# A change to a kernel

A Trainium2 kernel in raw Bass. Each change is traced through the code before it is run; then its result is given, and at the end why.

## The inputs

From the reference program:

~~~python
kernel_name = 'mk_adj_preln_d4_adj_r2_d3ab20'
~~~

The reference program's inputs, by name, type and shape:

~~~text
x: float32 [16, 512, 128]
adj: float32 [16, 512, 512]
nodemask: float32 [16, 512]
L0_gnn_W: float32 [128, 4, 32]
L0_gnn_a_src: float32 [4, 32]
L0_gnn_a_dst: float32 [4, 32]
L0_gnn_bias: float32 [128]
L1_gnn_W: float32 [7, 144, 128]
L1_gnn_W_edges: float32 [7, 16]
L1_gnn_b: float32 [512, 128]
L2_gnn_W: float32 [128, 128]
L2_gnn_b: float32 [128]
L3_gnn_gamma: float32 [128]
L3_gnn_beta: float32 [128]
L3_gnn_W_self: float32 [128, 128]
L3_gnn_W_neigh: float32 [128, 128]
~~~

## The kernel

This version passes the check below. Parts that the changes do not touch are left out, as marked.

~~~python
from contextlib import ExitStack
import concourse.bass as bass
from concourse import mybir
fp32 = mybir.dt.float32
bf16 = mybir.dt.bfloat16
ALU = mybir.AluOpType
ACT = mybir.ActivationFunctionType
AX = mybir.AxisListType
GRAPHS, N, F = 16, 512, 128
P = 128
T = N // P
HEADS = 4
# ... lines 13 to 17 left out
PARTS = 3
LN_EPS, DEG_EPS = 1e-5, 1e-8
SLOPE, SHIFT, EDGE = 0.2, 64.0, 0.5
ACT_SET = "natural_log_exp_and_others"
class Graph:
    def __init__(self, off, it=None):
        self.off, self.it, self.par = off, it, off % 2
# ... lines 25 to 29 left out
    def all(self, per):
        return self.th(per, per)
# ... lines 32 to 34 left out
    def has(self, n):
        return self.it is not None or self.off >= n
    def before(self, n):
        return Graph(self.off - n, self.it)
def of_graph(piece):
    return lambda g: None if g is None else piece(g)
def graph_kernel(nc, x, adj, nodemask, w0, a_src, a_dst, bias0, w1, w_edges, b1, w2, b2,
                 gamma, beta, w_self, w_neigh, out):
    ctx = ExitStack()
    with ctx:
        def sb(name, shape, dt=fp32):
            return ctx.enter_context(nc.sbuf_tensor(name, shape, dt))
        def sem(name):
            return ctx.enter_context(nc.semaphore(name))
        ident = sb("ident", [P, P])
# ... lines 50 to 52 left out
        w0c = sb("w0c", [P, F + 2 * HEADS])
        a_bc = sb("a_bc", [P, 2, F])
        wa_tmp = sb("wa_tmp", [P, 2, F])
        bias0_bc = sb("bias0_bc", [P, F])
        b2_bc = sb("b2_bc", [P, F])
        gamma_bc = sb("gamma_bc", [P, F])
        beta_bc = sb("beta_bc", [P, F])
        b1_sb = sb("b1_sb", [P, T, F])
        w1_sb = sb("w1_sb", [P, RELS, F])
        w1_edge = sb("w1_edge", [REL, RELS, F])
        edge_t = sb("edge_t", [REL, RELS])
        c_row = sb("c_row", [1, RELS, F])
        c_left = sb("c_left", [1, RELS * F])
        c_parts = sb("c_parts", [1, PARTS, RELS * F], bf16)
        c_rows = sb("c_rows", [P, RELS * F], bf16)
        ident_b = sb("ident_b", [P, P], bf16)
# ... lines 69 to 76 stand in the diff
        adj_tr = [sb(f"adj_tr{i}", [P, T, N]) for i in range(2)]
        x_in = [sb(f"x_in{i}", [P, T, F]) for i in range(2)]
        x1 = [sb(f"x1_{i}", [P, T, F]) for i in range(2)]
        y_out = sb("y_out", [P, T, F])
        sums = [sb(f"sums{i}", [P, 2, T]) for i in range(2)]
        deg = [sb(f"deg{i}", [P, 3, T]) for i in range(2)]
        zero_deg = [sb(f"zero_deg{i}", [P, 2, T]) for i in range(2)]
        deg_pow = [sb(f"deg_pow{i}", [P, 3, T]) for i in range(2)]
        scales = [sb(f"scales{i}", [P, 4, T]) for i in range(2)]
        sum_left = sb("sum_left", [P, 2, T])
        sum_cols = [sb(f"sum_cols{i}", [P, T, P], bf16) for i in range(2)]
        junk = sb("junk", [P, T, N], bf16)
        xb = [sb(f"xb{i}", [P, T, F]) for i in range(2)]
        st0 = sb("st0", [P, T, 6])
        mv0 = sb("mv0", [P, T, 2])
        ve0 = sb("ve0", [P, T])
# ... lines 93 to 95 left out
        h0t = sb("h0t", [P, N])
        mask = sb("mask", [P, T, N], bf16)
        nmask = sb("nmask", [P, T, N], bf16)
# ... lines 99 to 109 left out
        parts = [sb(f"part{i}", [P, T, HEADS, VAL], bf16) for i in range(PARTS)]
        pos = [sb(f"pos{i}", [P, T, N], bf16) for i in range(2)]
# ... lines 112 to 116 left out
        att = sb("att", [P, T, F])
        xe = sb("xe", [P, T, F])
        xf = sb("xf", [P, T, F])
        stl = sb("stl", [P, T, 6])
        mvl = sb("mvl", [P, T, 2])
        vel = sb("vel", [P, T])
        rstdl = sb("rstdl", [P, T])
        gl = sb("gl", [P, T, F])
        h1 = sb("h1", [P, T, F])
        h1t = sb("h1t", [P, N])
        aht = sb("aht", [P, N])
        atht = sb("atht", [P, N])
        sum_rows = sb("sum_rows", [P, N], bf16)
        x1b = sb("x1b", [P, T, F])
        best = sb("best", [P, T, F])
# ... lines 132 to 140 stand in the diff
        ve4 = sb("ve4", [P, T])
# ... lines 142 to 150 stand in the diff
        lg = sb("lg", [P, T, F])
        sp = sb("sp", [P, T, F])
        early_t = [ctx.enter_context(nc.psum_tensor(f"early_t{i}", [P, N], fp32)) for i in range(2)]
        early_a = ctx.enter_context(nc.psum_tensor("early_a", [P, 2, 512], fp32))
        late_a = [ctx.enter_context(nc.psum_tensor(f"late_a{i}", [P, 2, 512], fp32)) for i in range(2)]
        bank = [late_a[0][:, 0, :], late_a[0][:, 1, :], late_a[1][:, 0, :], late_a[1][:, 1, :]]
        gate_dve = sem("gate_dve")
        s_const = sem("s_const")
        s_adj = [sem(f"s_adj{i}") for i in range(2)]
        s_x = [sem(f"s_x{i}") for i in range(2)]
        s_store = sem("s_store")
        s_pool = sem("s_pool")
# ... lines 163 to 168 stand in the diff
        edges = sem("edges")
        nedges = sem("nedges")
        deg_in = sem("deg_in")
        deg_out = sem("deg_out")
        deg_ok = sem("deg_ok")
        cols_ok = sem("cols_ok")
        xb_ok = sem("xb_ok")
        bn0 = sem("bn0")
        pow0 = sem("pow0")
        cen0 = sem("cen0")
        h0_ok = sem("h0_ok")
        h0t_ps = sem("h0t_ps")
        h0t_sb = sem("h0t_sb")
        proj_ps = sem("proj_ps")
        hv_ok = sem("hv_ok")
# ... lines 184 to 200 left out
        num_ok = sem("num_ok")
        mean_ps = sem("mean_ps")
        end0 = sem("end0")
        bnl = sem("bnl")
        powl = sem("powl")
        cenl = sem("cenl")
        hl = sem("hl")
        sums_ps = sem("sums_ps")
        sums_sb = sem("sums_sb")
        h1t_ps = sem("h1t_ps")
        h1t_sb = sem("h1t_sb")
        hw_ps = sem("hw_ps")
        best_ok = sem("best_ok")
        x1b_ok = sem("x1b_ok")
        x2_ok = sem("x2_ok")
# ... lines 216 to 237 stand in the diff
        y_ok = sem("y_ok")
        CONST_LOADS = 13 + RELS
        block = ctx.enter_context(nc.Block())
        def run_steps(eng, step):
            step(None, None, Graph(0))
            step(None, Graph(0), Graph(1))
            with eng.Fori(0, (GRAPHS - 2) // 2) as it:
                for u in range(2):
                    step(Graph(u, it), Graph(1 + u, it), Graph(2 + u, it))
            step(Graph(GRAPHS - 2), Graph(GRAPHS - 1), None)
            step(Graph(GRAPHS - 1), None, None)
        @block.sync
        def _(sync):
            def load(g):
                if g.has(2):
                    sync.wait_ge(h1t_ps, g.before(2).th(3, 3))
                sync.dma_start(adj_in[g.par][:, :, :], adj[bass.ts(g.number(), 1), :, :].rearrange(
                    "g (t p) m -> p (g t) m", p=P)).then_inc(s_adj[g.par], 16)
# ... lines 256 to 259 left out
                sync.dma_start(x_in[g.par][:, :, :], x[bass.ts(g.number(), 1), :, :].rearrange(
                    "g (t p) f -> p (g t) f", p=P)).then_inc(s_x[g.par], 16)
            def store(g):
                sync.wait_ge(y_ok, g.all(1))
# ... lines 264 to 275 left out
        def _(pool):
            nc.gpsimd.memset(ident[:], 0.0).then_inc(s_pool, 1)
            pool.wait_ge(s_pool, 1)
            nc.gpsimd.affine_select(out=ident[:], in_=ident[:], compare_op=ALU.not_equal, fill=1.0,
                                    base=0, pattern=[[-1, P]], channel_multiplier=1).then_inc(s_pool, 1)
            nc.gpsimd.memset(half_neg[:], -0.5).then_inc(s_pool, 1)
            pool.wait_ge(s_pool, 3)
            @of_graph
            def add_bias(g):
                pool.wait_ge(s_x[g.par], g.loaded())
                if g.has(2):
                    pool.wait_ge(end0, g.before(2).all(7))
                nc.gpsimd.tensor_tensor(xb[g.par][:], x_in[g.par][:], bias0_bc[:].unsqueeze(1).broadcast_to([P, T, F]),
                                        ALU.add).then_inc(xb_ok, 1)
# ... lines 290 to 294 left out
            def degrees(g):
                pool.wait_ge(deg_in, g.all(3))
                nc.gpsimd.tensor_tensor(deg_pow[g.par][:].rearrange("p a t -> p (a t)"),
                                        deg[g.par][:].rearrange("p a t -> p (a t)"),
                                        half_neg[:], ALU.pow).then_inc(deg_out, 1)
            @of_graph
            def values(g):
# ... lines 302 to 305 left out
                for k in range(2):
                    last = nc.gpsimd.tensor_tensor(
                        val[:, :, :, k * GRP:k * GRP + HF],
                        hv[:].rearrange("p t (h f) -> p t h f", h=HEADS),
                        val[:, :, :, k * GRP + HF:k * GRP + GRP].broadcast_to([P, T, HEADS, HF]), ALU.mult)
# ... lines 311 to 318 left out
            def add_b1(g):
# ... lines 320 to 322 left out
                nc.gpsimd.tensor_tensor(x1b[:], x1[g.par][:], b1_sb[:], ALU.add).then_inc(x1b_ok, 1)
# ... lines 324 to 330 left out
                degrees(n)
                rstd(3)(g)
                rstd(1)(n)
            run_steps(nc.gpsimd, step)
        @block.scalar
        def _(act):
            nc.scalar.preload_act_table_set(ACT_SET)
            small = [
                (w0c[:, 0:F], w0.rearrange("d h f -> d (h f)")),
                (a_bc[:, 0, :], a_src.rearrange("h f -> (h f)").partition_broadcast(P)),
                (a_bc[:, 1, :], a_dst.rearrange("h f -> (h f)").partition_broadcast(P)),
                (bias0_bc[:], bias0.partition_broadcast(P)),
                (b2_bc[:], b2.partition_broadcast(P)),
                (gamma_bc[:], gamma.partition_broadcast(P)),
                (beta_bc[:], beta.partition_broadcast(P)),
# ... lines 346 to 352 stand in the diff
            for dst, src in small:
                act.dma_start(dst, src).then_inc(s_const, 16)
            for n, r in enumerate(ORDER):
                act.dma_start(w1_sb[:, n, :], w1[r, 0:F, :]).then_inc(s_const, 16)
            act.dma_start(edge_t[:], w_edges.rearrange("r d -> d r"), allow_slow_non_contiguous=True).then_inc(s_rows, 16)
            act.wait_ge(s_setup, 8)
            for row in range(2 * PARTS + 1):
                lo, hi = ((2, 4), (0, 2), (4, 7))[row // PARTS]
                act.dma_start(c_rows[row * PARTS:(row + 1) * PARTS, lo * F:hi * F],
                              c_parts[0:1, :, lo * F:hi * F]).then_inc(s_rows, 16)
            def scaled(dst, src, scale, func=ACT.Copy):
                for t in range(T):
                    last = nc.scalar.activation(dst[:, t, :], src[:, t, :], func, scale=scale[:, t:t + 1])
                return last
            @of_graph
            def adjacency(g):
                for t in range(T):
                    act.wait_ge(adj_ps, g.th(t + 1, T))
                    if t == 0:
                        if g.has(2):
                            act.wait_ge(g3_ps, g.before(2).all(1))
# ... lines 374 to 377 left out
                    nc.scalar.activation(adj_tr[g.par][:, t, :], early_t[t % 2][:], ACT.Copy,
                                         accum_out=sums[g.par][:, 0, t:t + 1]).then_inc(adj_sb, 1)
            @of_graph
            def row_sums(g):
                act.wait_ge(s_adj[g.par], g.loaded())
                if g.has(1):
                    act.wait_ge(row_sum, g.before(1).all(1))
                for t in range(T):
                    last = nc.scalar.activation(junk[:, t, :], adj_in[g.par][:, t, :], ACT.Copy,
                                                accum_out=sums[g.par][:, 1, t:t + 1])
                last.then_inc(row_sum, 1)
            @of_graph
            def hidden0(g):
# ... lines 391 to 394 left out
                scaled(h0, g0, rstd0).then_inc(h0_ok, 1)
            @of_graph
            def h0_transposed(g):
# ... lines 398 to 400 left out
                nc.scalar.copy(h0t[:], early_t[0][:]).then_inc(h0t_sb, 1)
            @of_graph
            def projected(g):
# ... lines 404 to 408 left out
                nc.scalar.copy(hv[:].rearrange("p (a b) f -> p a b f", a=2),
# ... lines 410 to 418 left out
            def weights(g):
# ... lines 420 to 423 left out
                nc.scalar.activation(val[:, :, :, GRP + HF], s_rel[:], ACT.Exp, bias=shift_c[:, 0:1],
                                     scale=SLOPE).then_inc(b_ok, 1)
# ... lines 426 to 430 left out
            def part_hi(g):
# ... lines 432 to 434 left out
                nc.scalar.copy(parts[0][:], val[:]).then_inc(hi_ok, 1)
            @of_graph
            def part_mid(g):
                act.wait_ge(rest_ok, g.all(1))
                nc.scalar.copy(parts[1][:], rest[:]).then_inc(mid_ok, 1)
            @of_graph
            def sums_across(g):
# ... lines 442 to 444 left out
                nc.scalar.copy(sum_rows[:], bank[3].bitcast(bf16)[:, 0:N]).then_inc(sums_sb, 1)
            @of_graph
            def hidden1(g):
# ... lines 448 to 451 left out
                scaled(h1, gl, rstdl).then_inc(hl, 1)
            def operand(k, dst):
                @of_graph
                def piece(g):
                    act.wait_ge(h1t_ps, g.th(k + 1, 3))
                    nc.scalar.copy(dst[:], bank[k]).then_inc(h1t_sb, 1)
                return piece
            @of_graph
            def hidden2(g):
                act.wait_ge(powl, g.th(2, 3))
                act.wait_ge(cenl, g.th(2, 3))
                if g.has(1):
                    act.wait_ge(h2t_ps, g.before(1).all(1))
                scaled(h2, gl, rstdl).then_inc(hl, 1)
            @of_graph
            def h2_transposed(g):
                act.wait_ge(h2t_ps, g.all(1))
# ... lines 469 to 506 stand in the diff
                nc.scalar.activation(mag[:], pre[:], ACT.Abs).then_inc(soft, 1)
                act.wait_ge(soft, g.th(1, 3))
                nc.scalar.activation(ex[:], mag[:], ACT.Exp, scale=-1.0).then_inc(soft, 1)
                act.wait_ge(soft, g.th(2, 3))
                nc.scalar.activation(lg[:], ex[:], ACT.Ln, bias=1.0).then_inc(soft, 1)
            act.wait_ge(s_setup, 4)
            def step(p, g, n):
                adjacency(n)
                sums_across(g)
                operand(0, h1t)(g)
                hidden0(n)
                h0_transposed(n)
                operand(1, aht)(g)
                projected(n)
                weights(n)
                operand(2, atht)(g)
                no_edges(n)
                part_hi(n)
                part_mid(n)
                softplus(p)
                row_sums(n)
# ... lines 528 to 540 stand in the diff
            V = nc.vector
            V.memset(c_rows[:], 0.0)
            V.memset(shift_c[:], SHIFT)
            V.memset(mean_w[:], 1.0 / N)
            for i in range(2):
                V.memset(sum_cols[i][:, :, 7 * PARTS:P], 0.0)
                last = V.memset(sum_cols[i][:, :, 6 * PARTS:7 * PARTS], 1.0)
            last.then_inc(s_setup, 1)
# ... lines 549 to 555 stand in the diff
            dve.wait_ge(s_setup_pe, 1)
            V.tensor_copy(w2_t[:], early_t[0][:, 0:P])
            V.tensor_copy(mask_t[:].rearrange("p g t -> p (g t)"), early_t[0][:, P:P + GRAPHS * T])
            V.tensor_copy(c_row[:].rearrange("p r f -> p (r f)"),
                          early_a[0:1, :, :].rearrange("p a n -> p (a n)")[:, 0:RELS * F]).then_inc(s_setup, 1)
            dve.wait_ge(s_setup, 3)
            c_flat = c_row[:].rearrange("p r f -> p (r f)")
            V.tensor_copy(c_parts[:, 0, :], c_flat).then_inc(s_setup, 1)
            dve.wait_ge(s_setup, 4)
            V.tensor_tensor(c_left[:], c_flat, c_parts[:, 0, :], ALU.subtract).then_inc(s_setup, 1)
            dve.wait_ge(s_setup, 5)
            V.tensor_copy(c_parts[:, 1, :], c_left[:]).then_inc(s_setup, 1)
            dve.wait_ge(s_setup, 6)
            V.tensor_tensor(c_parts[:, 2, :], c_left[:], c_parts[:, 1, :], ALU.subtract).then_inc(s_setup, 1)
            V.tensor_copy(ident_b[:], ident[:]).then_inc(s_setup, 1)
            def norm(src, g, stats, mv, ve, cen, relu, bn, per, k, cen_sig):
# ... lines 572 to 580 left out
                V.tensor_scalar(ve[:], mv[:, :, 1], LN_EPS, None, ALU.add).then_inc(bn, 1)
                for t in range(T):
                    if relu:
                        last = V.tensor_scalar(cen[:, t, :], src[:, t, :], mv[:, t, 0:1], 0.0,
                                               ALU.subtract, ALU.max)
                    else:
                        last = V.tensor_scalar(cen[:, t, :], src[:, t, :], mv[:, t, 0:1], None,
                                               ALU.subtract)
                last.then_inc(cen_sig, 1)
            @of_graph
            def norm0(g):
                dve.wait_ge(s_x[g.par], g.loaded())
                if g.has(1):
                    dve.wait_ge(h0_ok, g.before(1).all(1))
                norm(x_in[g.par], g, st0, mv0, ve0, g0, True, bn0, 3, 0, cen0)
            @of_graph
            def edge_mask(g):
                dve.wait_ge(adj_sb, g.all(T))
                if g.has(1):
                    dve.wait_ge(nedges, g.before(1).all(1))
                if g.has(1):
                    dve.wait_ge(pos_ok, g.before(1).all(HEADS))
                V.tensor_scalar(mask[:], adj_tr[g.par][:], EDGE, None, ALU.is_gt).then_inc(edges, 1)
            @of_graph
# ... lines 605 to 611 stand in the diff
                V.tensor_scalar(deg[g.par][:, 0, :], sums[g.par][:, 1, :], 1.0, DEG_EPS, ALU.add, ALU.add
                                ).then_inc(deg_in, 1)
                dve.wait_ge(deg_in, g.th(2, 3))
                V.tensor_tensor(deg[g.par][:, 1:3, :], sums[g.par][:], zero_deg[g.par][:], ALU.add
                                ).then_inc(deg_in, 1)
                cols = sum_cols[g.par][:, :, 0:6 * PARTS].rearrange("p t (a i j) -> p a t i j", a=2, i=PARTS)
                thrice = [P, 2, T, PARTS]
                if g.has(2):
                    dve.wait_ge(sums_ps, g.before(2).all(1))
                V.tensor_copy(cols[:, :, :, 0, :], sums[g.par][:].unsqueeze(3).broadcast_to(thrice)).then_inc(cols_ok, 1)
                dve.wait_ge(cols_ok, g.th(1, 4))
                V.tensor_tensor(sum_left[:], sums[g.par][:], cols[:, :, :, 0, 0], ALU.subtract).then_inc(cols_ok, 1)
                dve.wait_ge(cols_ok, g.th(2, 4))
                V.tensor_copy(cols[:, :, :, 1, :], sum_left[:].unsqueeze(3).broadcast_to(thrice)).then_inc(cols_ok, 1)
                dve.wait_ge(cols_ok, g.th(3, 4))
                V.tensor_tensor(cols[:, :, :, 2, :], sum_left[:].unsqueeze(3).broadcast_to(thrice), cols[:, :, :, 1, :],
                                ALU.subtract).then_inc(cols_ok, 1)
            @of_graph
            def scores(g):
# ... lines 631 to 643 left out
                V.tensor_scalar(neg_s[:], sd[:, :, 0, :], -1.0, None, ALU.mult).then_inc(negs_ok, 1)
            @of_graph
            def node_scales(g):
                dve.wait_ge(deg_out, g.all(1))
                sc, dp, zd = scales[g.par], deg_pow[g.par], zero_deg[g.par]
                V.tensor_tensor(sc[:, 0, :], zd[:, 0, :], dp[:, 1, :], ALU.subtract)
                V.tensor_tensor(sc[:, 1, :], dp[:, 2, :], zd[:, 1, :], ALU.subtract)
                V.tensor_tensor(sc[:, 2, :], dp[:, 0, :],
                                mask_t[:, bass.ts(g.number(), 1), :].rearrange("p g t -> p (g t)"), ALU.mult
# ... lines 653 to 658 left out
            def weights(g):
                dve.wait_ge(smax_ps, g.all(1))
                top = early_a[:, 1, 0:HEADS].unsqueeze(1).broadcast_to([P, T, HEADS])
                V.tensor_tensor(s_rel[:], sd[:, :, 0, :], top, ALU.subtract)
                V.tensor_tensor(d_top[:], sd[:, :, 1, :], top, ALU.add).then_inc(rel_ok, 1)
                dve.wait_ge(rel_ok, g.th(1, 2))
                V.tensor_scalar(d_low[:], d_top[:], SLOPE - 1.0, 0.0, ALU.mult, ALU.min).then_inc(rel_ok, 1)
            @of_graph
            def part_rest(g):
# ... lines 668 to 670 left out
                V.tensor_tensor(rest[:], val[:], parts[0][:], ALU.subtract).then_inc(rest_ok, 1)
            @of_graph
            def part_lo(g):
# ... lines 674 to 676 left out
                V.tensor_tensor(parts[2][:], rest[:], parts[1][:], ALU.subtract).then_inc(lo_ok, 1)
            def head(h):
                @of_graph
                def piece(g):
# ... lines 681 to 687 left out
                    for t in range(T):
                        last = V.scalar_tensor_tensor(pos[h % 2][:, t, :], early_t[(h + 1) % 2][:],
                                                      neg_s[:, t, h:h + 1], mask[:, t, :],
                                                      ALU.is_gt, ALU.mult)
                    last.then_inc(pos_ok, 1)
                return piece
            def pair(g, q):
# ... lines 695 to 703 left out
                for a in range(2):
                    last = V.tensor_tensor(low[:, 2 * a:2 * a + 2, :, :], acc[a][:, :, :, GRP:VAL],
                                           a2[:, 2 * a:2 * a + 2, hs].unsqueeze(3).broadcast_to([P, 2, 2, GRP]),
                                           ALU.mult)
                last.then_inc(low_ok, 1)
                dve.wait_ge(low_ok, g.th(q + 1, 2))
                for a in range(2):
                    last = V.tensor_tensor(num[:, 2 * a:2 * a + 2, hs, :], acc[a][:, :, :, 0:GRP],
                                           low[:, 2 * a:2 * a + 2, :, :], ALU.subtract)
                last.then_inc(num_ok, 1)
            @of_graph
            def attention(g):
# ... lines 716 to 719 left out
                V.tensor_tensor(den[:], num[:, :, :, HF], empty[:], ALU.add).then_inc(end0, 1)
                dve.wait_ge(mean_ps, g.all(1))
                V.tensor_tensor(xe[:].rearrange("p t (h f) -> p t h f", h=HEADS),
                                early_t[1][:, 0:F].rearrange("p (h f) -> p h f", h=HEADS).unsqueeze(1).broadcast_to(
                                    [P, T, HEADS, HF]),
                                empty[:].unsqueeze(3).broadcast_to([P, T, HEADS, HF]), ALU.mult).then_inc(end0, 1)
# ... lines 726 to 729 left out
                V.tensor_tensor(xf[:], xe[:], xb[g.par][:], ALU.add).then_inc(end0, 1)
                dve.wait_ge(end0, g.th(4, 7))
                V.tensor_tensor(att[:].rearrange("p t (h f) -> p t h f", h=HEADS), num[:, :, :, 0:HF],
                                rden[:].unsqueeze(3).broadcast_to([P, T, HEADS, HF]), ALU.mult).then_inc(end0, 1)
# ... lines 734 to 736 left out
                V.tensor_tensor(x1[g.par][:], att[:], xf[:], ALU.add).then_inc(end0, 1)
            @of_graph
            def norm1(g):
# ... lines 740 to 742 left out
                norm(x1[g.par], g, stl, mvl, vel, gl, True, bnl, 12, 0, cenl)
            def largest(t):
                @of_graph
                def piece(g):
                    dve.wait_ge(hw_ps, g.th(t + 1, T))
                    V.tensor_reduce(best[:, t, :], late_a[t % 2][:].rearrange("p a n -> p (a n)")[:, 0:RELS * F]
                                    .rearrange("p (r f) -> p f r", f=F), AX.X, ALU.max).then_inc(best_ok, 1)
                return piece
            @of_graph
            def residual1(g):
                dve.wait_ge(best_ok, g.all(T))
                dve.wait_ge(x1b_ok, g.all(1))
                V.tensor_tensor(x2[:], best[:], x1b[:], ALU.add).then_inc(x2_ok, 1)
            @of_graph
            def norm2(g):
                dve.wait_ge(x2_ok, g.all(1))
# ... lines 759 to 771 stand in the diff
            @of_graph
            def norm3(g):
                dve.wait_ge(x3_ok, g.all(1))
                dve.wait_ge(hl, g.th(2, 2))
                norm(x3, g, stl, mvl, vel, gl, True, bnl, 12, 2, cenl)
            @of_graph
            def norm4(g):
                dve.wait_ge(cenl, g.th(3, 3))
                for t in range(T):
                    last = V.bn_stats(stl[:, t, :], gl[:, t, :])
                last.then_inc(bnl, 1)
                dve.wait_ge(bnl, g.th(10, 12))
                dve.sem_inc(gate_dve, 1)
                for t in range(T):
                    last = V.bn_aggr(mv4[:, t, :], stl[:, t, :])
                last.then_inc(bnl, 1)
                dve.wait_ge(bnl, g.th(11, 12))
                V.scalar_tensor_tensor(ve4[:], vel[:], LN_EPS, mv4[:, :, 1], ALU.mult, ALU.add).then_inc(bnl, 1)
                for t in range(T):
                    last = V.scalar_tensor_tensor(xg[:, t, :], gl[:, t, :], mv4[:, t, 0:1], gamma_bc[:],
                                                  ALU.subtract, ALU.mult)
                last.then_inc(xg_ok, 1)
            @of_graph
            def affine(g):
# ... lines 796 to 802 stand in the diff
                                                  ALU.mult, ALU.add)
# ... lines 804 to 816 stand in the diff
                dve.wait_ge(pre_ok, g.all(1))
                V.scalar_tensor_tensor(sp[:], pre[:], 0.0, lg[:], ALU.max, ALU.add).then_inc(sp_ok, 1)
                dve.wait_ge(sp_ok, g.all(1))
                V.tensor_tensor(y_out[:], sp[:], x3[:], ALU.add).then_inc(y_ok, 1)
            def step(p, g, n):
                norm0(n)
                edge_mask(n)
                scores(n)
                head(0)(n)
                top_score(n)
                weights(n)
                head(1)(n)
                largest(0)(g)
                part_rest(n)
                largest(1)(g)
                part_lo(n)
                largest(2)(g)
                largest(3)(g)
                residual1(g)
                norm2(g)
# ... lines 837 to 843 stand in the diff
                residual2(g)
                norm3(g)
                norm4(g)
                affine(g)
                node_scales(n)
                attention(n)
                norm1(n)
                laplace(g)
            run_steps(nc.vector, step)
        @block.tensor
        def _(pe):
            mm, tr = nc.tensor.matmul, nc.tensor.transpose
            pe.wait_ge(s_pool, 2)
            pe.wait_ge(s_const, 16 * CONST_LOADS)
            pe.wait_ge(s_rows, 16)
            tr(early_t[0][:, 0:P], w2_in[:], ident[:])
            tr(early_t[0][:, P:P + GRAPHS * T], mask_in[:], ident[0:GRAPHS * T, 0:GRAPHS * T])
            for n, r in enumerate(ORDER):
                last = mm(early_a[0:1, n // 4, (n % 4) * F:(n % 4 + 1) * F], edge_t[:, r:r + 1], w1_edge[:, r, :],
# ... lines 863 to 866 left out
            def adjacency(g):
                pe.wait_ge(s_adj[g.par], g.loaded())
                for t in range(T):
# ... lines 870 to 877 left out
                    for i in range(T):
                        last = tr(early_t[t % 2][:, i * P:(i + 1) * P], adj_in[g.par][:, i, t * P:(t + 1) * P],
                                  ident[:])
                    last.then_inc(adj_ps, 1)
            @of_graph
            def h0_transposed(g):
                pe.wait_ge(adj_sb, g.th(3, T))
                pe.wait_ge(h0_ok, g.all(1))
                for t in range(T):
                    last = tr(early_t[0][:, t * P:(t + 1) * P], h0[:, t, :], ident[:])
                last.then_inc(h0t_ps, 1)
            @of_graph
            def project(g):
# ... lines 891 to 893 left out
                for t in range(T):
                    last = mm(early_a[:, t // 2, (t % 2) * 136:(t % 2 + 1) * 136], h0t[:, t * P:(t + 1) * P], w0c[:],
                              start=True, stop=True)
                last.then_inc(proj_ps, 1)
            def head(h):
                @of_graph
                def piece(g):
# ... lines 901 to 903 left out
                    if hh == 0:
# ... lines 905 to 910 left out
                        for i in range(T):
                            for t in range(T):
                                for n in range(PARTS):
                                    o = (i % 2) * 2 * VAL
                                    mm(early_a[:, i // 2, o:o + 2 * VAL].rearrange("p (h v) -> p h v", h=2)[:, :, GRP:VAL],
                                       nmask[:, t, i * P:(i + 1) * P], parts[n][:, t, 2 * q:2 * q + 2, GRP:VAL],
                                       start=(i % 2 == 0 and t == 0 and n == 0), stop=False, skip_group_check=True)
                    pe.wait_ge(pos_ok, g.th(h + 1, HEADS))
                    for i in range(T):
                        o = ((i % 2) * 2 + hh) * VAL
                        for t in range(T):
                            for n in range(PARTS):
                                last = mm(early_a[:, i // 2, o:o + VAL], pos[h % 2][:, t, i * P:(i + 1) * P],
                                          parts[n][:, t, h, :], start=False,
                                          stop=(i % 2 == 1 and hh == 1 and t == T - 1 and n == PARTS - 1),
                                          skip_group_check=True)
# ... lines 927 to 934 left out
            def top_rows(g):
                pe.wait_ge(smaxp_ok, g.all(1))
                pe.wait_ge(hv_ok, g.all(1))
                tr(early_a[0:HEADS, 0, 0:P], smax_p[:], ident[:]).then_inc(smaxp_ps, 1)
            @of_graph
            def top_all(g):
                pe.wait_ge(smaxt_ok, g.all(1))
                mm(early_a[:, 1, 0:HEADS], smax_t[:, 0:1].broadcast_to([HEADS, P]), ident[0:HEADS, 0:HEADS],
                   start=True, stop=True).then_inc(smax_ps, 1)
            def spread(g, h):
                if h == 0:
                    pe.wait_ge(adj_sb, g.all(T))
                elif h == 1:
                    pe.wait_ge(h0t_sb, g.all(1))
                else:
                    pe.wait_ge(pos_ok, g.th(h - 1, HEADS))
                for i in range(T):
                    last = tr(early_t[(h + 1) % 2][:, i * P:(i + 1) * P],
                              sd[:, i, 1, h:h + 1].broadcast_to([P, P]), ident[:])
                last.then_inc(dbc_ps, 1)
            @of_graph
            def finish(g):
                pe.wait_ge(pos_ok, g.th(3, HEADS))
                for t in range(T):
                    last = mm(early_t[1][:, 0:F], mean_w[:], hv[:, t, :], start=(t == 0), stop=(t == T - 1))
                last.then_inc(mean_ps, 1)
            @of_graph
# ... lines 962 to 968 stand in the diff
                pe.wait_ge(hl, g.th(1, 2))
                if g.has(1):
                    pe.wait_ge(xnt_sb, g.before(1).all(1))
                for t in range(T):
                    last = tr(bank[0][:, t * P:(t + 1) * P], h1[:, t, :], ident[:])
                last.then_inc(h1t_ps, 1)
                if g.has(1):
                    pe.wait_ge(pre_ok, g.before(1).all(1))
                pe.wait_ge(adj_sb, g.all(T))
                for t in range(T):
                    last = mm(bank[1], h1[:, t, :], adj_tr[g.par][:, t, :], start=(t == 0), stop=(t == T - 1))
                last.then_inc(h1t_ps, 1)
            @of_graph
            def norm1_tr(g):
                for t in range(T):
                    last = mm(bank[2], h1[:, t, :], adj_in[g.par][:, t, :], start=(t == 0), stop=(t == T - 1))
                last.then_inc(h1t_ps, 1)
            @of_graph
            def relations(g):
                pe.wait_ge(s_rows, 16 * 8)
                for t in range(T):
                    if t == 0:
                        pe.wait_ge(h1t_sb, g.th(3, 3))
                        pe.wait_ge(sums_sb, g.all(1))
                    elif t >= 2:
                        pe.wait_ge(best_ok, g.th(t - 1, T))
                    blk = slice(t * P, (t + 1) * P)
                    acc = late_a[t % 2]
                    mm(acc[:, 0, 0:2 * F], aht[:, blk], w1_sb[:, 0:2, :], start=True, stop=False, skip_group_check=True)
                    mm(acc[:, 0, 2 * F:4 * F], atht[:, blk], w1_sb[:, 2:4, :], start=False, stop=False, skip_group_check=True)
                    mm(acc[:, 0, :], sum_rows[:, blk], c_rows[:, 0:4 * F], start=False, stop=True, skip_group_check=True)
                    mm(acc[:, 1, 0:3 * F], h1t[:, blk], w1_sb[:, 4:7, :], start=True, stop=False)
                    mm(acc[:, 1, 0:3 * F], sum_rows[:, blk], c_rows[:, 4 * F:7 * F], start=False, stop=True
                       ).then_inc(hw_ps, 1)
            @of_graph
            def conv(g):
                pe.wait_ge(hl, g.th(2, 2))
                pe.wait_ge(best_ok, g.all(T))
# ... lines 1007 to 1053 stand in the diff
                h0_transposed(n)
                project(n)
                spread01(n)
                top_rows(n)
                norm1_tr(g)
                top_all(n)
                relations(g)
                head(0)(n)
# ... lines 1062 to 1068 stand in the diff
                norm3(g)
                laplace(g)
            run_steps(nc.tensor, step)
_INS = ["x", "adj", "nodemask", "L0_gnn_W", "L0_gnn_a_src", "L0_gnn_a_dst", "L0_gnn_bias", "L1_gnn_W",
        "L1_gnn_W_edges", "L1_gnn_b", "L2_gnn_W", "L2_gnn_b", "L3_gnn_gamma", "L3_gnn_beta",
        "L3_gnn_W_self", "L3_gnn_W_neigh"]
_OUT = ((GRAPHS, N, F), "float32")
def kernel(**inputs):
    import numpy as np
    import concourse.bacc as bacc
    from concourse.bass_utils import run_bass_kernel_spmd as run
    nc = bacc.Bacc("TRN2", target_bir_lowering=False, num_devices=1)
    arrays, args = {}, []
    for name in _INS:
        a = np.ascontiguousarray(inputs[name])
        arrays[f"in_{name}"] = a
# ... lines 1085 to 1089 left out
~~~

## The check

Each version is built for the chip and then run in the instruction-level simulator with its race detector on. The run must end, and the outputs must be finite and agree with the reference within bounds. A version can fail by a data race, a semaphore race, a deadlock, NaN or inf, wrong values, a read of memory that it has not written, or a refusal by the build. The simulator fills memory that was never written with NaN and refuses most reads of bytes that still belong to an earlier tile.

## Change 1, to the kernel above

~~~diff
--- before.py
+++ after.py
@@ -69,8 +69,11 @@
         w2_in = sb("w2_in", [P, F])
         w2_t = sb("w2_t", [P, F])
         w3_self = sb("w3_self", [P, F])
-        w3_neigh = sb("w3_neigh", [P, F])
-        w3_sum = sb("w3_sum", [P, F])
+        w3_both = sb("w3_both", [P, 2, F])
+        b2_left = sb("b2_left", [P, F])
+        b2_parts = sb("b2_parts", [P, PARTS, F], bf16)
+        b2_rows = sb("b2_rows", [P, F], bf16)
+        ones_b = sb("ones_b", [P, P], bf16)
         mask_in = sb("mask_in", [GRAPHS * T, P])
         mask_t = sb("mask_t", [P, GRAPHS, T])
         adj_in = [sb(f"adj_in{i}", [P, T, N]) for i in range(2)]
@@ -132,9 +135,7 @@
         x2 = sb("x2", [P, T, F])
         h2 = sb("h2", [P, T, F])
         h2t = sb("h2t", [P, N])
-        lin2 = sb("lin2", [P, T, F])
         y2 = sb("y2", [P, T, F])
-        ay2t = sb("ay2t", [P, N])
         r2 = sb("r2", [P, T, F])
         x3 = sb("x3", [P, T, F])
         mv4 = sb("mv4", [P, T, 2])
@@ -142,9 +143,8 @@
         xg = sb("xg", [P, T, F])
         xn = sb("xn", [P, T, F])
         xnt = sb("xnt", [P, N])
+        u3 = sb("u3", [P, T, F])
         z3 = sb("z3", [P, T, F])
-        g3t = sb("g3t", [P, N])
-        p2 = sb("p2", [P, T, F])
         pre = sb("pre", [P, T, F])
         mag = sb("mag", [P, T, F])
         ex = sb("ex", [P, T, F])
@@ -163,6 +163,7 @@
         s_setup = sem("s_setup")
         s_setup_pe = sem("s_setup_pe")
         s_rows = sem("s_rows")
+        s_b2 = sem("s_b2")
         adj_ps = sem("adj_ps")
         adj_sb = sem("adj_sb")
         row_sum = sem("row_sum")
@@ -216,22 +217,18 @@
         h2t_ps = sem("h2t_ps")
         h2t_sb = sem("h2t_sb")
         lin2_ps = sem("lin2_ps")
-        lin2_ok = sem("lin2_ok")
         y2_ok = sem("y2_ok")
         ay2_ps = sem("ay2_ps")
-        ay2_sb = sem("ay2_sb")
-        back_ps = sem("back_ps")
         r2_ok = sem("r2_ok")
         x3_ok = sem("x3_ok")
         xg_ok = sem("xg_ok")
         xn_ok = sem("xn_ok")
         xnt_ps = sem("xnt_ps")
         xnt_sb = sem("xnt_sb")
+        lap_ps = sem("lap_ps")
+        u3_ok = sem("u3_ok")
         z3_ok = sem("z3_ok")
         g3_ps = sem("g3_ps")
-        g3_sb = sem("g3_sb")
-        p3_ps = sem("p3_ps")
-        p2_ok = sem("p2_ok")
         pre_ok = sem("pre_ok")
         soft = sem("soft")
         sp_ok = sem("sp_ok")
@@ -346,7 +343,7 @@
                 (b1_sb[:], b1.rearrange("(t p) f -> p t f", p=P)),
                 (w2_in[:], w2),
                 (w3_self[:], w_self),
-                (w3_neigh[:], w_neigh),
+                (w3_both[:, 1, :], w_neigh),
                 (mask_in[:], nodemask.rearrange("g (t p) -> (g t) p", p=P)),
                 (w1_edge[:], w1[:, F:F + REL, :].rearrange("r d o -> d r o")),
             ]
@@ -469,38 +466,30 @@
                 nc.scalar.copy(h2t[:], bank[0]).then_inc(h2t_sb, 1)
             @of_graph
             def conv_in(g):
-                act.wait_ge(lin2_ok, g.all(1))
-                scaled(y2, lin2, deg_pow[g.par][:, 0, :]).then_inc(y2_ok, 1)
-            @of_graph
-            def conv_out(g):
+                act.wait_ge(lin2_ps, g.all(1))
+                scaled(y2, bank[1].rearrange("p (t f) -> p t f", t=T), deg_pow[g.par][:, 0, :]).then_inc(y2_ok, 1)
+            @of_graph
+            def conv_relu(g):
                 act.wait_ge(ay2_ps, g.all(1))
-                nc.scalar.copy(ay2t[:], bank[2]).then_inc(ay2_sb, 1)
-            @of_graph
-            def conv_relu(g):
-                act.wait_ge(back_ps, g.all(1))
                 if g.has(1):
                     act.wait_ge(x3_ok, g.before(1).all(1))
-                scaled(r2, bank[3].rearrange("p (t f) -> p t f", t=T), scales[g.par][:, 2, :],
+                scaled(r2, bank[2].rearrange("p (t f) -> p t f", t=T), scales[g.par][:, 2, :],
                        ACT.Relu).then_inc(r2_ok, 1)
-            @of_graph
-            def laplace_in(g):
-                act.wait_ge(xn_ok, g.all(1))
-                scaled(z3, xn, scales[g.par][:, 1, :]).then_inc(z3_ok, 1)
             @of_graph
             def xn_transposed(g):
                 act.wait_ge(xnt_ps, g.all(1))
                 nc.scalar.copy(xnt[:], bank[0]).then_inc(xnt_sb, 1)
             @of_graph
-            def laplace_out(g):
-                act.wait_ge(g3_ps, g.all(1))
-                nc.scalar.copy(g3t[:], bank[1]).then_inc(g3_sb, 1)
-            @of_graph
-            def laplace_scaled(g):
-                act.wait_ge(p3_ps, g.all(1))
+            def laplace_in(g):
+                act.wait_ge(lap_ps, g.all(1))
+                for t in range(T):
+                    last = nc.scalar.activation(u3[:, t, :], late_a[1][:, t // 2, (t % 2) * 2 * F + F:(t % 2 + 1) * 2 * F],
+                                                ACT.Copy, scale=scales[g.par][:, 1, t:t + 1])
+                last.then_inc(u3_ok, 1)
                 if g.has(1):
                     act.wait_ge(pre_ok, g.before(1).all(1))
-                scaled(p2, bank[3].rearrange("p (t f) -> p t f", t=T), scales[g.par][:, 0, :]
-                       ).then_inc(p2_ok, 1)
+                nc.scalar.copy(z3[:].rearrange("p (a b) f -> p a b f", a=2),
+                               late_a[1][:].rearrange("p a (b c) -> p a b c", b=2)[:, :, :, 0:F]).then_inc(z3_ok, 1)
             @of_graph
             def softplus(g):
                 act.wait_ge(pre_ok, g.all(1))
@@ -528,13 +517,10 @@
                 hidden2(g)
                 h2_transposed(g)
                 conv_in(g)
-                conv_out(g)
                 conv_relu(g)
+                xn_transposed(g)
                 laplace_in(g)
-                xn_transposed(g)
-                laplace_out(g)
                 hidden1(n)
-                laplace_scaled(g)
             run_steps(nc.scalar, step)
         @block.vector
         def _(dve):
@@ -549,7 +535,20 @@
             dve.wait_ge(s_const, 16 * CONST_LOADS)
             V.tensor_tensor(wa_tmp[:], a_bc[:], w0c[:, 0:F].unsqueeze(1).broadcast_to([P, 2, F]), ALU.mult
                             ).then_inc(s_setup, 1)
-            V.tensor_tensor(w3_sum[:], w3_self[:], w3_neigh[:], ALU.add)
+            V.tensor_tensor(w3_both[:, 0, :], w3_self[:], w3_both[:, 1, :], ALU.add)
+            V.memset(ones_b[:], 1.0)
+            V.tensor_copy(b2_parts[:, 0, :], b2_bc[:]).then_inc(s_b2, 1)
+            dve.wait_ge(s_b2, 1)
+            V.tensor_tensor(b2_left[:], b2_bc[:], b2_parts[:, 0, :], ALU.subtract).then_inc(s_b2, 1)
+            V.tensor_scalar(b2_rows[:], b2_parts[:, 0, :], ident[:, 0:1], None, ALU.mult).then_inc(s_b2, 1)
+            dve.wait_ge(s_b2, 2)
+            V.tensor_copy(b2_parts[:, 1, :], b2_left[:]).then_inc(s_b2, 1)
+            dve.wait_ge(s_b2, 4)
+            V.tensor_tensor(b2_parts[:, 2, :], b2_left[:], b2_parts[:, 1, :], ALU.subtract).then_inc(s_b2, 1)
+            V.scalar_tensor_tensor(b2_rows[:], b2_parts[:, 1, :], ident[:, 1:2], b2_rows[:], ALU.mult, ALU.add
+                                   ).then_inc(s_b2, 1)
+            dve.wait_ge(s_b2, 6)
+            V.scalar_tensor_tensor(b2_rows[:], b2_parts[:, 2, :], ident[:, 2:3], b2_rows[:], ALU.mult, ALU.add)
             dve.wait_ge(s_setup, 2)
             V.tensor_reduce(w0c[:, F:F + 2 * HEADS], wa_tmp[:].rearrange("p a (h f) -> p (a h) f", h=HEADS),
                             AX.X, ALU.add)
@@ -605,7 +604,7 @@
             def degrees(g):
                 dve.wait_ge(row_sum, g.all(1))
                 if g.has(2):
-                    dve.wait_ge(p3_ps, g.before(2).all(1))
+                    dve.wait_ge(g3_ps, g.before(2).all(1))
                 if g.has(2):
                     dve.wait_ge(deg_ok, g.before(2).all(1))
                 V.tensor_scalar(zero_deg[g.par][:], sums[g.par][:], 0.0, None, ALU.is_equal).then_inc(deg_in, 1)
@@ -759,13 +758,6 @@
                 dve.wait_ge(hl, g.th(1, 2))
                 norm(x2, g, stl, mvl, vel, gl, True, bnl, 12, 1, cenl)
             @of_graph
-            def conv(g):
-                dve.wait_ge(lin2_ps, g.all(1))
-                if g.has(1):
-                    dve.wait_ge(y2_ok, g.before(1).all(1))
-                V.tensor_tensor(lin2[:], bank[1].rearrange("p (t f) -> p t f", t=T),
-                                b2_bc[:].unsqueeze(1).broadcast_to([P, T, F]), ALU.add).then_inc(lin2_ok, 1)
-            @of_graph
             def residual2(g):
                 dve.wait_ge(r2_ok, g.all(1))
                 V.tensor_tensor(x3[:], x2[:], r2[:], ALU.add).then_inc(x3_ok, 1)
@@ -796,7 +788,6 @@
                 dve.wait_ge(powl, g.all(3))
                 dve.wait_ge(xg_ok, g.all(1))
                 if g.has(1):
-                    dve.wait_ge(z3_ok, g.before(1).all(1))
                     dve.wait_ge(xnt_ps, g.before(1).all(1))
                 for t in range(T):
                     last = V.scalar_tensor_tensor(xn[:, t, :], xg[:, t, :], rstdl[:, t:t + 1], beta_bc[:],
@@ -804,13 +795,16 @@
                 last.then_inc(xn_ok, 1)
             @of_graph
             def laplace(g):
-                dve.wait_ge(p2_ok, g.all(1))
+                dve.wait_ge(g3_ps, g.all(1))
+                dve.wait_ge(z3_ok, g.all(1))
                 if g.has(1):
                     dve.wait_ge(s_store, g.before(1).all(16))
                 if g.has(1):
                     dve.wait_ge(soft, g.before(1).all(3))
-                V.tensor_tensor(pre[:], p2[:], bank[2].rearrange("p (t f) -> p t f", t=T), ALU.add
-                                ).then_inc(pre_ok, 1)
+                for t in range(T):
+                    last = V.scalar_tensor_tensor(pre[:, t, :], bank[1][:, t * F:(t + 1) * F], scales[g.par][:, 0, t:t + 1],
+                                                  z3[:, t, :], ALU.mult, ALU.add)
+                last.then_inc(pre_ok, 1)
             @of_graph
             def softplus(g):
                 dve.wait_ge(soft, g.all(3))
@@ -837,7 +831,6 @@
                 softplus(p)
                 degrees(n)
                 head(2)(n)
-                conv(g)
                 if n:
                     pair(n, 0)
                 head(3)(n)
@@ -962,7 +955,7 @@
             def norm1(g):
                 pe.wait_ge(cols_ok, g.all(4))
                 if g.has(1):
-                    pe.wait_ge(p2_ok, g.before(1).all(1))
+                    pe.wait_ge(z3_ok, g.before(1).all(1))
                 for t in range(T):
                     last = tr(bank[3].bitcast(bf16)[:, t * P:(t + 1) * P], sum_cols[g.par][:, t, :], ident_b[:])
                 last.then_inc(sums_ps, 1)
@@ -1007,47 +1000,42 @@
                 for t in range(T):
                     last = tr(bank[0][:, t * P:(t + 1) * P], h2[:, t, :], ident[:])
                 last.then_inc(h2t_ps, 1)
+                mm(bank[1], ones_b[:], b2_rows[:].unsqueeze(1).broadcast_to([P, T, F]), start=True, stop=False,
+                   skip_group_check=True)
                 pe.wait_ge(h2t_sb, g.all(1))
                 for t in range(T):
-                    last = mm(bank[1][:, t * F:(t + 1) * F], h2t[:, t * P:(t + 1) * P], w2_t[:], start=True, stop=True)
+                    last = mm(bank[1][:, t * F:(t + 1) * F], h2t[:, t * P:(t + 1) * P], w2_t[:], start=False,
+                              stop=(t == T - 1), skip_group_check=True)
                 last.then_inc(lin2_ps, 1)
             @of_graph
             def conv_product(g):
                 pe.wait_ge(y2_ok, g.all(1))
-                for t in range(T):
-                    mm(bank[2], y2[:, t, :], adj_tr[g.par][:, t, :], start=(t == 0), stop=False, skip_group_check=True)
-                for t in range(T):
-                    last = mm(bank[2][:, t * P:(t + 1) * P], y2[:, t, :], ident[:], start=False, stop=(t == T - 1),
-                              skip_group_check=True)
+                for i in range(T):
+                    own = bank[2][:, i * F:(i + 1) * F]
+                    for t in range(T):
+                        mm(own, adj_tr[g.par][:, t, i * P:(i + 1) * P], y2[:, t, :], start=(t == 0), stop=False)
+                    last = mm(own, ident[:], y2[:, i, :], start=False, stop=True)
                 last.then_inc(ay2_ps, 1)
-            @of_graph
-            def back(g):
-                pe.wait_ge(ay2_sb, g.all(1))
-                for t in range(T):
-                    last = tr(bank[3][:, t * P:(t + 1) * P], ay2t[:, t * P:(t + 1) * P], ident[:])
-                last.then_inc(back_ps, 1)
             @of_graph
             def norm3(g):
                 pe.wait_ge(xn_ok, g.all(1))
                 for t in range(T):
                     last = tr(bank[0][:, t * P:(t + 1) * P], xn[:, t, :], ident[:])
                 last.then_inc(xnt_ps, 1)
-                pe.wait_ge(z3_ok, g.all(1))
-                pe.wait_ge(lin2_ok, g.all(1))
-                for t in range(T):
-                    last = mm(bank[1], z3[:, t, :], adj_tr[g.par][:, t, :], start=(t == 0), stop=(t == T - 1))
-                last.then_inc(g3_ps, 1)
             @of_graph
             def laplace(g):
                 pe.wait_ge(xnt_sb, g.all(1))
-                pe.wait_ge(ay2_sb, g.all(1))
-                for t in range(T):
-                    mm(bank[2][:, t * F:(t + 1) * F], xnt[:, t * P:(t + 1) * P], w3_sum[:], start=True, stop=True)
-                pe.wait_ge(g3_sb, g.all(1))
                 pe.wait_ge(r2_ok, g.all(1))
                 for t in range(T):
-                    last = mm(bank[3][:, t * F:(t + 1) * F], g3t[:, t * P:(t + 1) * P], w3_neigh[:], start=True, stop=True)
-                last.then_inc(p3_ps, 1)
+                    last = mm(late_a[1][:, t // 2, (t % 2) * 2 * F:(t % 2 + 1) * 2 * F], xnt[:, t * P:(t + 1) * P],
+                              w3_both[:], start=True, stop=True)
+                last.then_inc(lap_ps, 1)
+                pe.wait_ge(u3_ok, g.all(1))
+                for i in range(T):
+                    for t in range(T):
+                        last = mm(bank[1][:, i * F:(i + 1) * F], adj_tr[g.par][:, t, i * P:(i + 1) * P], u3[:, t, :],
+                                  start=(t == 0), stop=(t == T - 1))
+                last.then_inc(g3_ps, 1)
             def step(p, g, n):
                 adjacency(n)
                 norm1(g)
@@ -1062,7 +1050,6 @@
                 head(1)(n)
                 conv(g)
                 conv_product(g)
-                back(g)
                 head(2)(n)
                 head(3)(n)
                 finish(n)
~~~

### Trace

1. The hunks, in order.
 - Buffers: `w3_neigh`/`w3_sum` become `w3_both [P,2,F]`. New `b2_left`, `b2_parts` (bf16), `b2_rows` (bf16), `ones_b` (bf16) and `u3`. `lin2`, `ay2t`, `g3t`, `p2` go.
 - Semaphores: new `s_b2`, `lap_ps`, `u3_ok`. `lin2_ok`, `ay2_sb`, `back_ps`, `g3_sb`, `p3_ps`, `p2_ok` go.
 - The load list: `w_neigh` goes to `w3_both[:, 1, :]`.
 - Scalar: `conv_in` reads bank 1, `conv_relu` reads bank 2, `laplace_in` reads banks 2 and 3 and writes `u3`, `z3`. The step order changes.
 - Vector setup: splits b2 into three bf16 parts, and places them in rows 0 to 2 of `b2_rows` by columns of `ident`.
 - Vector: `degrees` waits on `g3_ps`, `conv` goes, `affine` loses a wait, `laplace` reads bank 1 and `z3`.
 - Tensor: `norm1` waits on `z3_ok`; `conv`, `conv_product`, `norm3`, `laplace` are reworked; `back` goes.

2. Vector setup, counts on `s_b2`. Copy of part 0: 1. `b2_left`: 2. First `b2_rows`: 3. Part 1: 4. Part 2: 5. Second `b2_rows`: 6. `wait_ge(s_b2, 1)` covers the reads of part 0; 2 covers `b2_left`; 4 covers part 1 and the first `b2_rows`; 6 covers part 2 and the second `b2_rows`. All increments come from one engine whose queue is strict FIFO, so each value names one set of finished instructions. The same-engine reads carry the waits that the Trainium skill asks for on the Vector engine. This chain is sound.

3. Vector setup, sources. `b2_bc` and `w3_both[:, 1, :]` come from loads counted in `s_const`: 13 entries plus 7 relations make 20 = `CONST_LOADS`, and the full 320 is awaited first. That closes those two.
 The other new source is `ident[:, 0:1]`, `ident[:, 1:2]`, `ident[:, 2:3]`. Who writes `ident`, and what orders that before this read? The Pool engine does: `nc.gpsimd.memset(ident[:], 0.0).then_inc(s_pool, 1)`, then `affine_select(out=ident[:] ...).then_inc(s_pool, 1)`. Completion is `s_pool` = 2.

4. Following the Vector stream from its start to the first read of `ident`. The printed lines and the diff context meet without a gap: `V = nc.vector`, memsets of `c_rows`, `shift_c`, `mean_w`, `sum_cols` with one `s_setup` increment, `dve.wait_ge(s_const, 16 * CONST_LOADS)`, the `wa_tmp` product, `w3_both`, `ones_b`, part 0, `dve.wait_ge(s_b2, 1)`, `b2_left`, then `V.tensor_scalar(b2_rows[:], b2_parts[:, 0, :], ident[:, 0:1], ...)`.
 The waits on that path are `s_const` and `s_b2` only. Neither is `s_pool`.

5. Does `s_const` carry Pool's progress indirectly? Its increments come from the scalar queue: `act.dma_start(dst, src).then_inc(s_const, 16)` and the `w1_sb` loads. Before them the scalar stream has `preload_act_table_set` and the list, with no wait at all. So these loads can finish with the Pool engine still at its memset.
 `s_b2` is raised by the Vector engine alone. No path from Pool to the read exists.

6. Was the ordering there for the earlier reader? In the old code the Vector engine's first read of `ident` in the printed setup is `V.tensor_copy(ident_b[:], ident[:])`, after `dve.wait_ge(s_setup_pe, 1)`. The tensor stream first does `pe.wait_ge(s_pool, 2)` and only then the setup transposes and products; the increment of `s_setup_pe` is in or just after that part, partly left out. So the old read follows Pool through the tensor engine. The new reads of `ident` all stand before `dve.wait_ge(s_setup, 2)` and hence before `wait_ge(s_setup_pe, 1)`. They lost that cover. The pair `affine_select` write against `tensor_scalar` pointer read of `ident` is unordered: a data race on SBUF. In time the loads take microseconds and Pool likely finishes first, so the values may well be right; a detector of missing order does not depend on that.

7. Bias matmul. `ones_b` (bf16) by `b2_rows` broadcast to `[P,T,F]`, 512 columns, one bank: it adds rows 0 to 2 of `b2_rows`, and other rows are zero, as `ident` columns 0 to 2 have only one 1 each. `start=True` clears bank 1, then the four products run with `start=False` and add. Bank 1 was last read by `largest(2)`, and `conv` waits for all of `best_ok`. Closed.

8. `conv_product`. `adj_tr[q, t, iP+p]` holds adj[iP+p, tP+q], so `mm(own, adj_tr[:, t, block i], y2[:, t, :])` gives (A y) for block i, nodes on partitions, and the identity product adds y. Each of the four groups is finished before the next `start` clears the bank's bits; the data stays. Bank 2 matches the reader in `conv_relu`, behind `ay2_ps`. Values agree with the old chain.

9. `laplace`. For t = 0..3 the outputs are bank 2 columns 0 to 255 and 256 to 511, then bank 3 the same. `pe.wait_ge(r2_ok, ...)` covers the scalar read of bank 2; bank 3 was last read by `largest(3)`, covered by `best_ok`. `laplace_in` takes `F` to `2F` of each piece (x w_neigh) into `u3`, and `0` to `F` (x times the sum) into `z3`. Then bank 1 takes A u3; its last reader was `conv_in`, covered by `y2_ok` in `conv_product`. `scales[...,0,:]` is applied by row afterwards, which commutes with the product on features.

10. Across graphs. `norm1` waits for `z3_ok` of the previous graph before bank 3, and `norm1_tr` on bank 2 follows it in queue order. Bank 1 is guarded by `pre_ok` of the previous graph. `u3` of graph g is written after `lap_ps(g)`, which follows the products of g-1 on the in-order matmul stream. `z3` waits for `pre_ok` of g-1. `xn` keeps `xnt_ps`. No cycle shows: `lap_ps`, `u3_ok`, `g3_ps`, `pre_ok` run forward.

11. Weighing. Steps 7 to 10 find no fault in the steady state, and step 2 none in the count. Steps 3 to 6 find a missing order that stands on every schedule: the Vector engine reads `ident` during setup with no wait that Pool's `affine_select` precedes. It is also met first, before any graph. The forecast is a data race reported on `ident`.

Verdict before the run: it fails with a data race (chance of passing: 5 in 100).

### Result

The version failed with a data race.

~~~text
RaceCondition: Single-core race (core 0)
READ(ident) without proper synchronization with prior op WRITE(ident) which is Pool instruction #7, but this READ is only synchronized with Pool instructions through #4.
Prior Instruction I-124 :  PL TensorScalarAffineSelect out=[dt.float32@ident_set:[[128, 128], [1, 128]]] in=[R[Pool_val_1065353216_125], dt.float32@ident_set:[[128, 128], [1, 128]]] base=0 pattern=[[-1, 128]] channel_multiplier=1 compare_op=AluOpType.not_equal fill_value=nan  update:S[s_pool]++1
Current Instruction I-763 : DVE TensorScalarPtr out=[dt.bfloat16@b2_rows_set:[[128, 128], [1, 128]]] in=[dt.bfloat16@b2_parts_set:[[384, 128], [1, 128]], dt.float32@ident_set:[[128, 128], [1, 1]]] op0=AluOpType.mult reverse0=False op1=AluOpType.bypass reverse1=False apply_transpose=False is_tensor_scalar_addr=False is_scalar_tensor_tensor=False is_tensor_tensor_scan=False negate_second_output=False  update:S[s_b2]++1
~~~

## Trying a fix

Steps 3 to 6 of the trace found this. The message's WRITE is Pool instruction #7, I-124, the `affine_select` on `ident`; its READ is I-763, the first `b2_rows` product reading `ident[:, 0:1]`, ordered with Pool only through #4. A Vector wait for `s_pool` 2 before it also covers columns 1 and 2.

~~~diff
--- before.py
+++ after.py
@@ -541,4 +541,5 @@
             dve.wait_ge(s_b2, 1)
             V.tensor_tensor(b2_left[:], b2_bc[:], b2_parts[:, 0, :], ALU.subtract).then_inc(s_b2, 1)
+            dve.wait_ge(s_pool, 2)
             V.tensor_scalar(b2_rows[:], b2_parts[:, 0, :], ident[:, 0:1], None, ALU.mult).then_inc(s_b2, 1)
             dve.wait_ge(s_b2, 2)
~~~

Count 2 is raised by `affine_select`, and the tensor stream already waits for the same count. The third `s_pool` increment follows the two counted ones, and Pool's printed setup waits for nothing from Vector, so neither a semaphore race nor a cycle is expected. All three pointer reads stand behind the wait. The remaining risk is a fault in the reworked graph steps that the early stop hid; the bank and buffer guards recounted there appear complete. Chance of passing: 88 in 100.

The patched version failed with a data race.

~~~text
RaceCondition: Single-core race (core 0)
WRITE(x3) without proper synchronization with prior op READ(x3) which is DVE instruction #2101, but this WRITE is only synchronized with DVE instructions through #2100.
Prior Instruction I-1783 : DVE TensorTensor wait:S[sp_ok]>=15 out=[dt.float32@y_out_set:[[512, 128], [1, 512]]] in=[dt.float32@sp_set:[[512, 128], [1, 512]], dt.float32@x3_set:[[512, 128], [1, 512]]] op=AluOpType.add  update:S[y_ok]++1
Current Instruction I-1785 : DVE TensorTensor wait:S[r2_ok]>=16 out=[dt.float32@x3_set:[[512, 128], [1, 512]]] in=[dt.float32@x2_set:[[512, 128], [1, 512]], dt.float32@r2_set:[[512, 128], [1, 512]]] op=AluOpType.add  update:S[x3_ok]++1
~~~

### A second try, on top of the first

The first cause was right: the race on `ident` is gone, and another that it hid shows. The prior READ, DVE #2101 (I-1783), is the `y_out` sum of `softplus(p)`, reading `x3`; `sp_ok` 15 makes it graph 14. The WRITE (I-1785), `x3` in `residual2(g)` with `r2_ok` 16, is graph 15, ordered only through #2100. It is the step where `n` is None. The old Vector `conv(g)` stood between them; its `lin2_ok` led through `y2_ok`, `ay2_ps` and the transpose back to `r2_ok`, carrying the read. The change deleted `conv(g)`, so no printed increment that `r2_ok` follows comes after the read. A repair must wait for `y_ok` of graph g-1. `residual2` suits, being the writer; steps with `n` are likely covered by its work.

~~~diff
--- before.py
+++ after.py
@@ -762,4 +762,6 @@
             def residual2(g):
                 dve.wait_ge(r2_ok, g.all(1))
+                if g.has(1):
+                    dve.wait_ge(y_ok, g.before(1).all(1))
                 V.tensor_tensor(x3[:], x2[:], r2[:], ALU.add).then_inc(x3_ok, 1)
             @of_graph
~~~

For graph 15 the wait is for `y_ok` 15, raised by I-1783 itself, so the read is finished before `x3` is overwritten. In every step `softplus(p)` precedes `residual2(g)` on the Vector stream with p = g-1, and graph 0 skips the wait, so no cycle arises; the next `y_ok` increment follows the wait. For `xg`, `xn`, `sp` and `pre`, the recount of the last steps finds other waits. Another lost order in left-out lines, or wrong values, remains possible. Chance of passing: 87 in 100.

The patched version passed the check.

The run confirms both waits together and neither alone; no chip ran the patched version. It removes both reported races and keeps the change whole. For `x3`, both instructions stand on the Vector engine's strict FIFO queue, and no run shows that a chip's later write can overtake the earlier read; the second wait may do no more there than give the check the order it asks for. `residual2` now waits for the last graph's `y_out` sum. The second try's "must wait for `y_ok`" is too strict: a wait that any increment ordered after the read leads to would do, as the old `lin2_ok` did. Its "In every step" is too wide: the first two steps lack `p`, the last lacks `g`. Its "likely" needs no left-out line: the printed `degrees(n)` waits for its own `deg_in` increments, raised after `softplus(p)`.

## Why change 1 failed

Two rules decide the case. Engines run in parallel and only semaphores order them, as the Trainium skill's architecture overview states, so a reader on another engine needs a wait that its producer's increment, or one ordered after the producer's write, leads to. The printed older reader, `V.tensor_copy(ident_b[:], ident[:])`, had that at second hand, behind `dve.wait_ge(s_setup_pe, 1)`.

The second run gives the other rule. The check does not take the Vector queue's order as order between an earlier read and a later write of the same bytes; a semaphore, directly or through other engines, or an explicit drain must carry the read's completion. The deleted Vector `conv(g)` carried it by accident.

For `ident`, a chip could read an unfinished matrix and put a wrong b2 into every graph; the loads probably give Pool time enough (not run).

The trace in hindsight. The forecast before the change was right, and for the reported cause: steps 4 to 6 decided it and hold. Step 10 leaves out `x3`, so step 11's finding of no fault in steps 7 to 10 did not cover it. The second run reported that gap in the step that has `p` and `g` but no `n`; the first try's forecast had leaned on step 10's guards as apparently complete. Recounted: the load list has 13 entries, `s_b2` reaches 6, and `s_pool` reaches 2 at the `affine_select`. Step 3 took 7 relations although the line defining `RELS` is left out; the `c_rows` slices up to 7 support it. Step 6 rested partly on left-out lines for the increment of `s_setup_pe`. The patched version passed with a wait for each of the two faults.

To carry over. When a change adds setup reads of a constant built by another engine, find the wait on the reader's own stream that covers that producer; an older read of the same constant further down may be covered only by a wait the new reads precede. When a change deletes a stage, also ask in the first and last steps which orders its increments carried for other buffers.
